# A change to a kernel

A Trainium2 kernel in raw Bass. Each change is traced through the code before it is run; then its result is given, and at the end why.

## The inputs

The reference program's inputs, by name, type and shape:

~~~text
L0_attn_x: float32 [8, 1024, 128]
L0_attn_A_log: float32 [128, 16]
L0_attn_D_param: float32 [128]
L0_attn_Wd: float32 [128, 128]
L0_attn_bd: float32 [128]
L0_attn_WB: float32 [128, 16]
L0_attn_bB: float32 [16]
L0_attn_WC: float32 [128, 16]
L0_attn_bC: float32 [16]
L0_attn_Wr: float32 [128, 4]
L0_attn_br: float32 [4]
L0_attn_up_w: float32 [4, 128, 512]
L0_attn_up_b: float32 [4, 512]
L0_attn_down_w: float32 [4, 512, 128]
L0_attn_down_b: float32 [4, 128]
L0_attn_ln_w: float32 [128]
L0_attn_ln_b: float32 [128]
L0_ffn_w_gate: int32 [384, 128]
L0_ffn_w_up: int32 [384, 128]
L0_ffn_w_down: int32 [128, 384]
~~~

## The kernel

This version passes the check below. Parts that the changes do not touch are left out, as marked.

~~~python
from contextlib import ExitStack
import numpy as np
import concourse.bass as bass
from concourse import mybir
F32 = mybir.dt.float32
# ... lines 6 to 11 stand in the diff
NB, L, D = 8, 1024, 128
S = 16
E, F = 4, 512
NF = F // 128
H = 384
NH = H // 128
HALF = 512
NJ = HALF // 128
EPS = 1e-5
INV127 = 1.0 / 127.0
CLIP_B, CLIP_H = 2.0, 100.0
# ... lines 23 to 89 stand in the diff
        before, count = 0, None
        per = {"P": 0, "B": 0, "C": 0}
        for t in PE_STEPS:
            n = sum(x == bank for x in banks_of(t[2:]))
            per[t[1]] += n
            if t[1:] == (stage, *task):
                count = before + k + 1
            if self.runs[t[1]]:
# ... lines 98 to 104 stand in the diff
        def sb(name, shape, dt=F32):
            return ctx.enter_context(nc.sbuf_tensor(name, shape, dt))
        def pb(name, shape, dt=F32):
            return ctx.enter_context(nc.psum_tensor(name, shape, dt))
        def sem(name):
# ... lines 110 to 117 stand in the diff
        a_sb = sb("a_sb", [D, S])
        a_max = sb("a_max", [D, 1])
# ... lines 120 to 126 stand in the diff
        lnb_sb = sb("lnb_sb", [128, D])
        ident_wr = sb("ident_wr", [128, DE])
        ident = ident_wr[:, 0:D]
# ... lines 130 to 136 stand in the diff
        xT_sb = sb("xT_sb", [D, L])
        zb = sb("zb", [D, L])
# ... lines 139 to 153 left out
        delta = sb("delta", [D, L])
        dx = sb("dx", [D, L])
        x_again = sb("x_again", [D, L])
        decay = sb("decay", [D, NDECAY, L])
        inp = sb("inp", [D, L])
        state = sb("state", [D, L])
        prod = sb("prod", [D, NPROD, L])
# ... lines 161 to 174 stand in the diff
        x1h = sb("x1h", [D, HALF], F32R)
        x1l = sb("x1l", [D, HALF], F32R)
        hh = sb("hh", [128, NH, HALF])
        x2 = sb("x2", [128, 2, NJ, D])
# ... lines 179 to 181 left out
        rstd = sb("rstd", [128, 2, NJ])
# ... lines 183 to 188 stand in the diff
        filled = {n: sem(f"filled_{n}") for n in bank}
# ... lines 190 to 196 stand in the diff
        consts_ready = sem("consts_ready")
# ... lines 198 to 200 left out
        out_done = [sem(f"out_done{c}") for c in range(2)]
# ... lines 202 to 207 left out
        x_scaled = sem("x_scaled")
# ... lines 209 to 220 left out
        slow_steps = sem("slow_steps")
# ... lines 222 to 227 stand in the diff
        rstd_steps = sem("rstd_steps")
        normed = [sem(f"normed{c}") for c in range(2)]
# ... lines 230 to 241 stand in the diff
        def half(t, c):
            return t[:, c * HALF:(c + 1) * HALF]
        def by_token(n):
            return bank[n][:, :].rearrange("p (j d) -> p j d", j=NJ)
        block = ctx.enter_context(nc.Block())
        @block.sync
        def _(sp_):
            sp_.dma_start(xT_sb[:, :], xT[0]).then_inc(xT_in, 16)
            for dst, src in (
                (wd_sb[:, :], wd), (wbc_sb[:, :], wbc), (ident, ident_c), (bd_sb[:, :], bd), (bbc_sb[:, :], bbc),
# ... lines 252 to 277 stand in the diff
                    sp_.dma_start(xT_sb[:, :], xT[b]).then_inc(xT_in, 16)
                if it.runs["A"]:
                    b = it.b["A"]
# ... lines 281 to 301 stand in the diff
            def scan_operand(it, s, which):
                b = it.b["A"]
                ps, ready, used = (psB, b_ready, state_ready) if which == 0 else (psC, c_ready, prod_ready)
                wait(pe, used, S * b + s)
# ... lines 306 to 310 left out
            def fill(it, name, stage, task, k=0):
                wait(pe, drained[name], it.fills(name, stage, task, k) - 1)
            def run(it, stage, name, *args):
# ... lines 314 to 344 left out
                if name == "y_turn":
                    wait(pe, added, S * (b + 1))
                    for n, (j0, j1) in enumerate(Y_GROUPS):
                        t = banks[n]
                        fill(it, t, stage, task, n // 2)
                        for j in range(j0, j1):
# ... lines 351 to 377 stand in the diff
                    wait(pe, normed[c], 3 * b + 2)
                    fill(it, "T", stage, task)
                    for j in range(NJ):
                        mm = pe.transpose(bank["T"][:, j * 128:(j + 1) * 128], x1[:, c, j, :], ident)
# ... lines 382 to 388 stand in the diff
                        fill(it, u, stage, task, n // 2)
                        pe.matmul(bank[u][:, :], w[:, m * 128:(m + 1) * 128], x1h[:, :], start=True, stop=False)
                        pe.matmul(bank[u][:, :], w[:, m * 128:(m + 1) * 128], x1l[:, :], start=False, stop=True
                                  ).then_inc(filled[u], 1)
# ... lines 393 to 422 left out
        def _(act):
# ... lines 424 to 428 left out
            def run(it, stage, name, *args):
# ... lines 430 to 470 left out
                if name == "decay":
                    for s in range(*args):
                        if s == 0:
                            act.wait_ge(delta_next, b + 1)
                        wait(act, state_ready, S * b + s - NDECAY + 1)
# ... lines 476 to 498 stand in the diff
                    nc.scalar.activation(x1h[:, :], bank["T"][:, :], ACT.Copy).then_inc(x_high[c], 1)
                if name == "norm":
                    c, n = args
                    src, dst = ((moe, moe), (attn, x1), (x2, x2))[n]
                    act.wait_ge(rstd_ready[c], 3 * b + n + 1)
                    for j in range(NJ):
# ... lines 505 to 510 stand in the diff
                        u, nth = f"U{m % 2}", m // 2
                        act.wait_ge(filled[u], it.fills(u, stage, ("ff_up", c), nth))
                        nc.scalar.activation(hh[:, m, :], bank[u][:, :], ACT.Silu, scale=INV127
                                             ).then_inc(drained[u], 1)
# ... lines 515 to 522 left out
        def _(dve):
            v = nc.vector
            steps = [0]
            def setup(ins):
# ... lines 527 to 533 stand in the diff
            setup(v.memset(limits[:, 0:2], SAFE_B))
            setup(v.memset(limits[:, 2:3], SAFE_H))
            dve.wait_ge(first_in, 16 * FIRST)
# ... lines 537 to 540 left out
            setup(v.tensor_reduce(a_max[:, :], a_sb[:, :], X, ALU.max))
# ... lines 542 to 563 stand in the diff
                dve.wait_ge(x_again_in, 16 * (b + 1))
                v.tensor_tensor(inp[:, :], delta[:, :], psB[:, :], ALU.mult).then_inc(slow_steps, 1)
# ... lines 566 to 587 left out
            def run(it, stage, name, *args):
# ... lines 589 to 591 left out
                    v.tensor_reduce(bmax[:, :], bank["T"][:, 0:64 * NJ].rearrange("p (j s) -> p j s", s=32)[:, :, 0:S],
                                    X, ALU.max, apply_absolute_value=True).then_inc(drained["T"], 1)
# ... lines 594 to 607 left out
                    v.tensor_tensor_reduce(half(bnd, c), half(next_delta, c), bank["T"][:, :], 1.0, 0.0,
                                           ALU.mult, ALU.max, peak[:, c:c + 1]).then_inc(drained["T"], 1)
                if name == "majorant":
# ... lines 611 to 619 left out
                    v.tensor_tensor(over[:, :], peak[:, :], limits[:, :], ALU.is_gt).then_inc(flag_steps, 1)
                if name == "flag":
                    dve.wait_ge(filled["T"], it.fills("T", "P", ("flag",)))
                    v.tensor_reduce(clip_flag[:, :], bank["T"][0:1, 0:3], X, ALU.max).then_inc(drained["T"], 1)
# ... lines 624 to 668 stand in the diff
                        src = attn
                    else:
                        dve.wait_ge(filled["D"], it.fills("D", stage, ("ff_down", c)))
                        wait(dve, out_done[c], 16 * b)
                        v.scalar_tensor_tensor(out=x2[:, c, :, :].rearrange("p j d -> p (j d)"), in0=bank["D"][:, :],
                                               scalar=INV127, in1=x1[:, c, :, :].rearrange("p j d -> p (j d)"),
                                               op0=ALU.mult, op1=ALU.add).then_inc(drained["D"], 1)
# ... lines 676 to 691 left out
                    v.tensor_tensor(x1l[:, :], bank["T"][:, :], x1h[:, :].bitcast(F32), ALU.subtract
                                    ).then_inc(drained["T"], 1)
                if name == "ff_mul":
                    (c,) = args
                    for m in range(NH):
                        gate, up = f"U{m % 2}", f"U{(m + NH) % 2}"
                        dve.wait_ge(drained[gate], it.fills(gate, stage, ("ff_up", c), m // 2))
                        dve.wait_ge(filled[up], it.fills(up, stage, ("ff_up", c), (m + NH) // 2))
                        v.scalar_tensor_tensor(out=hh[:, m, :], in0=bank[up][:, :], scalar=INV127, in1=hh[:, m, :],
                                               op0=ALU.mult, op1=ALU.mult).then_inc(drained[up], 1)
            def body(it):
# ... lines 703 to 708 stand in the diff
                    v.tensor_tensor(dx[:, :], next_delta[:, :], xT_sb[:, :], ALU.mult).then_inc(dx_ready, 1)
# ... lines 710 to 748 left out
        def _(pool):
            g = nc.gpsimd
            def run(it, stage, name, *args):
# ... lines 752 to 757 left out
                if name == "bound_input":
                    pool.wait_ge(x_scaled, 2 * b + 1)
# ... lines 760 to 778 stand in the diff
                    wait(pool, normed[c], 3 * b + n)
# ... lines 780 to 798 left out
            def body(it):
# ... lines 800 to 804 left out
                for s in range(S):
                    for t in it.tasks(POOL_STEPS, 2 * s):
                        run(it, *t)
                    if it.runs["A"]:
                        pool.wait_ge(prod_ready, S * b + s + 1)
                        if s == 0:
# ... lines 811 to 817 stand in the diff
                        run(it, *t)
            iterate(pool, body)
def kernel(**inputs):
# ... lines 821 to 827 left out
    bcb = np.concatenate([a["attn_bB"], a["attn_bC"]])
# ... lines 829 to 842 stand in the diff
    }
    nc = bacc.Bacc("TRN2", target_bir_lowering=False, num_devices=1)
    feed, args = {}, []
    for name, v in arrays.items():
        v = np.ascontiguousarray(v)
        feed[f"in_{name}"] = v
        args.append(nc.dram_tensor(f"in_{name}", v.shape, mybir.dt.from_np(v.dtype), kind="ExternalInput").ap())
# ... lines 850 to 853 left out
~~~

## The check

Each version is built for the chip and then run in the instruction-level simulator with its race detector on. The run must end, and the outputs must be finite and agree with the reference within bounds. A version can fail by a data race, a semaphore race, a deadlock, NaN or inf, wrong values, a read of memory that it has not written, or a refusal by the build. The simulator fills memory that was never written with NaN and refuses most reads of bytes that still belong to an earlier tile. The race detector takes semaphore waits and drains, with what follows from them, as order. Queue order serves between TensorE's matmuls and transposes, except in the row-tile case below; on another engine it does not order a compute instruction's write after an earlier compute instruction's read, whatever the distance. It also counts as data races, when nothing orders them, two engines on one PSUM bank and 32-partition quadrant, reads included; two matmuls from different row tiles of one tiling mode into one bank and quadrant; and two Pool instructions in which different Q7 cores both read or both write the same 16 partitions, the cores being counted from each operand's start partition. A wait on an engine's compute instruction covers its earlier compute instructions. Most reads of SBUF or PSUM bytes last written under another tensor's name are refused, padding included.

## Change 1, to the kernel above

~~~diff
--- before.py
+++ after.py
@@ -6,6 +6,7 @@
 F32R = mybir.dt.float32r
 BF16 = mybir.dt.bfloat16
 I32 = mybir.dt.int32
+U32 = mybir.dt.uint32
 ALU = mybir.AluOpType
 ACT = mybir.ActivationFunctionType
 X = mybir.AxisListType.X
@@ -23,67 +24,79 @@
 SAFE_B, SAFE_H = 1.98, 90.0
 NDECAY = 8
 NPROD = 4
-FIRST, LATE = 8, 8
-SETUP_IDENTITY, SETUP = 7, 20
+FIRST, LATE = 8, 6
+SETUP_IDENTITY, SETUP = 7, 12
 Y_GROUPS = [(0, 3), (3, 6), (6, 8)]
 DE = D + E
+ROWS = 128
+NBLK = L // ROWS + E - 1
+GROUPS = [(0, 4), (4, 8), (8, NBLK)]
+NW = 3
+W_DOWN, W_UPB, W_DOWNB = F, 2 * F, 2 * F + NF
+W_COLS = 2 * F + NF + D
 PE_STEPS = [
-    (0, 'C', 'ff_up', 0), (0, 'B', 'y_turn'), (2, 'B', 'up', 0), (3, 'C', 'ff_down', 0),
-    (4, 'B', 'up', 1), (4, 'B', 'down', 0), (6, 'B', 'down', 1), (7, 'B', 'up', 2),
-    (9, 'B', 'up', 3), (10, 'P', 'z'), (11, 'P', 'bc'), (11, 'B', 'down', 2),
-    (13, 'B', 'down', 3), (14, 'P', 'b_turn'), (15, 'C', 'x_turn', 1), (16, 'B', 'up', 4),
-    (17, 'B', 'up', 5), (18, 'C', 'ff_up', 1), (19, 'B', 'down', 4), (20, 'B', 'down', 5),
-    (22, 'C', 'ff_down', 1), (23, 'B', 'up', 6), (24, 'P', 'b_spread', 0), (24, 'B', 'up', 7),
-    (25, 'P', 'b_spread', 1), (26, 'B', 'down', 6), (29, 'B', 'down', 7), (30, 'P', 'flag'),
-    (30, 'B', 'x_turn', 0),
+    (0, 'B', 'y_turn'), (5, 'B', 'rank'), (10, 'P', 'z'), (11, 'P', 'bc'), (13, 'P', 'b_turn'),
+    (14, 'B', 'sort_turn', 0), (14, 'B', 'sort_turn', 1), (15, 'B', 'sort_turn', 2), (15, 'B', 'up', 0),
+    (15, 'C', 'x_turn', 0), (16, 'B', 'up', 1), (16, 'B', 'down', 0), (17, 'B', 'up', 2), (17, 'B', 'down', 1),
+    (17, 'C', 'ff_up', 0), (18, 'B', 'up', 3), (18, 'B', 'down', 2), (19, 'B', 'up', 4), (19, 'B', 'down', 3),
+    (20, 'C', 'ff_down', 0), (20, 'B', 'up', 5), (20, 'B', 'down', 4), (21, 'B', 'up', 6), (21, 'B', 'down', 5),
+    (22, 'C', 'x_turn', 1), (22, 'B', 'up', 7), (22, 'B', 'down', 6), (23, 'C', 'ff_up', 1),
+    (24, 'B', 'up', 8), (24, 'B', 'down', 7), (24, 'P', 'b_spread', 0), (25, 'P', 'b_spread', 1),
+    (25, 'B', 'up', 9), (25, 'B', 'down', 8), (26, 'C', 'ff_down', 1), (26, 'B', 'up', 10), (26, 'B', 'down', 9),
+    (28, 'B', 'down', 10), (30, 'P', 'flag'),
 ]
 ACT_STEPS = [
-    (0, 'C', 'gate', 0), (1, 'B', 'y_copy'), (2, 'B', 'silu', 0), (3, 'B', 'silu', 1),
-    (4, 'B', 'router_exp'), (4, 'C', 'norm', 1, 0), (4, 'A', 'decay', 4, 9), (8, 'B', 'silu', 2), (9, 'B', 'silu', 3),
-    (9, 'C', 'norm', 0, 2), (10, 'P', 'z_copy'), (11, 'C', 'norm', 1, 1), (11, 'A', 'decay', 9, 12), (12, 'P', 'bc_copy'), (12, 'P', 'softplus'),
-    (14, 'P', 'bc_mid'), (15, 'C', 'x_high', 1), (16, 'B', 'silu', 4), (17, 'B', 'silu', 5),
-    (18, 'C', 'gate', 1), (19, 'B', 'norm', 0, 0), (19, 'A', 'decay', 12, 16), (23, 'B', 'silu', 6), (24, 'B', 'silu', 7),
-    (24, 'C', 'norm', 1, 2), (24, 'P', 'x_scaled'), (25, 'P', 'decay_bound'), (26, 'B', 'norm', 0, 1),
-    (26, 'P', 'decay', 0, 4), (30, 'B', 'x_high', 0),
+    (1, 'B', 'y_copy'), (3, 'B', 'router_exp'), (4, 'A', 'decay', 4, 9), (10, 'P', 'z_copy'),
+    (11, 'C', 'norm', 0, 0), (11, 'A', 'decay', 9, 12), (12, 'P', 'bc_copy'), (12, 'P', 'softplus'),
+    (13, 'P', 'bc_mid'), (14, 'C', 'norm', 1, 0), (14, 'B', 'sort_copy', 0), (15, 'B', 'sort_copy', 1),
+    (15, 'C', 'norm', 0, 1), (15, 'B', 'sort_copy', 2), (15, 'B', 'silu', 0), (16, 'C', 'x_high', 0),
+    (16, 'B', 'silu', 1), (17, 'B', 'silu', 2), (17, 'C', 'gate', 0), (18, 'B', 'silu', 3),
+    (19, 'B', 'silu', 4), (19, 'A', 'decay', 12, 16), (20, 'B', 'silu', 5), (20, 'C', 'norm', 1, 1),
+    (21, 'B', 'silu', 6), (22, 'C', 'x_high', 1), (22, 'B', 'silu', 7), (22, 'C', 'norm', 0, 2),
+    (23, 'C', 'gate', 1), (24, 'P', 'x_scaled'), (24, 'B', 'silu', 8), (25, 'B', 'silu', 9),
+    (25, 'P', 'decay_bound'), (26, 'B', 'silu', 10), (26, 'P', 'decay', 0, 4), (28, 'C', 'norm', 1, 2),
 ]
 DVE_STEPS = [
-    (0, 'C', 'ff_mul', 0), (2, 'B', 'router_shift'), (2, 'C', 'stats', 1, 0),
-    (4, 'C', 'ff_sum', 0), (5, 'B', 'router_pick'), (5, 'B', 'weigh', 0),
-    (7, 'B', 'weigh', 1), (8, 'C', 'stats', 1, 1), (14, 'B', 'weigh', 2), (14, 'B', 'weigh', 3), (15, 'P', 'b_max'),
-    (16, 'B', 'stats', 0, 0), (16, 'C', 'x_low', 1), (17, 'P', 'bc_low'), (19, 'C', 'ff_mul', 1), (20, 'P', 'delta'), (20, 'B', 'weigh', 4), (21, 'B', 'stats', 0, 1),
-    (21, 'B', 'weigh', 5), (22, 'C', 'ff_sum', 1), (24, 'P', 'bound', 0),
-    (26, 'P', 'bound', 1), (28, 'B', 'weigh', 6), (28, 'P', 'majorant'),
-    (30, 'B', 'weigh', 7), (30, 'P', 'flag'), (31, 'B', 'x_low', 0),
+    (2, 'B', 'router_shift'), (4, 'B', 'router_pick'), (6, 'B', 'slots'),
+    (10, 'C', 'combine', 0), (10, 'C', 'stats', 0, 0), (13, 'C', 'combine', 1), (13, 'C', 'stats', 1, 0),
+    (14, 'P', 'b_max'), (14, 'C', 'stats', 0, 1), (16, 'C', 'x_low', 0), (17, 'P', 'bc_low'),
+    (17, 'B', 'result', 0), (18, 'C', 'ff_mul', 0), (18, 'B', 'result', 1), (19, 'B', 'result', 2),
+    (19, 'C', 'stats', 1, 1), (20, 'B', 'result', 3), (20, 'P', 'delta'),
+    (21, 'C', 'ff_sum', 0), (21, 'B', 'result', 4), (22, 'B', 'result', 5), (22, 'C', 'x_low', 1), (23, 'B', 'result', 6),
+    (24, 'C', 'ff_mul', 1), (24, 'B', 'result', 7), (24, 'P', 'bound', 0), (26, 'P', 'bound', 1),
+    (26, 'B', 'result', 8), (27, 'C', 'ff_sum', 1), (27, 'B', 'result', 9), (28, 'P', 'majorant'),
+    (29, 'B', 'result', 10), (30, 'P', 'flag'),
 ]
 POOL_STEPS = [
-    (2, 'C', 'rstd', 1, 0), (5, 'C', 'affine', 1), (5, 'C', 'rstd', 0, 2), (7, 'B', 'mix', 0),
-    (7, 'B', 'mix', 1), (10, 'C', 'rstd', 1, 1), (12, 'P', 'bc_rest'), (14, 'B', 'mix', 2),
-    (14, 'B', 'mix', 3), (17, 'B', 'rstd', 0, 0), (19, 'B', 'affine', 0), (21, 'C', 'rstd', 1, 2),
-    (21, 'B', 'mix', 4), (23, 'B', 'mix', 5), (24, 'B', 'rstd', 0, 1), (25, 'P', 'bound_input'),
-    (28, 'B', 'mix', 6), (30, 'B', 'mix', 7),
+    (2, 'C', 'gather', 0), (2, 'C', 'gather', 1), (3, 'C', 'gather', 2), (3, 'C', 'gather', 3),
+    (4, 'C', 'gather', 4), (4, 'C', 'gather', 5), (5, 'C', 'gather', 6), (5, 'C', 'gather', 7),
+    (7, 'B', 'scatter', 0), (7, 'B', 'scatter', 1), (8, 'B', 'scatter', 2), (8, 'B', 'scatter', 3),
+    (9, 'B', 'scatter', 4), (9, 'B', 'scatter', 5), (10, 'B', 'scatter', 6), (10, 'B', 'scatter', 7),
+    (11, 'C', 'rstd', 0, 0), (12, 'C', 'affine', 0), (12, 'P', 'bc_rest'), (14, 'C', 'rstd', 1, 0),
+    (15, 'C', 'rstd', 0, 1), (16, 'C', 'affine', 1), (20, 'C', 'rstd', 1, 1), (21, 'C', 'rstd', 0, 2),
+    (25, 'P', 'bound_input'), (28, 'C', 'rstd', 1, 2),
 ]
 def banks_of(task):
     name = task[0]
     if name in ("z", "bc"):
         return ["U0", "U1"]
     if name == "up":
-        return ["U0", "U1"] * (NF // 2)
+        return [f"U{task[1] % 2}"]
     if name == "ff_up":
         return ["U0", "U1"] * NH
     if name == "y_turn":
         return ["T", "D", "T"]
-    if name == "down":
-        return ["T"] if task[1] in (0, 3, 5) else ["D"]
+    if name in ("down", "sort_turn"):
+        return ["T"] if task[1] % 2 else ["D"]
     return ["D"] if name == "ff_down" else ["T"]
 class Iteration:
     def __init__(self, i):
-        full = not isinstance(i, int)
         offset = {"P": 1, "A": 0, "B": -1, "C": -2}
         self.b, self.runs, self.ran = {}, {}, {}
         for stage, d in offset.items():
             self.b[stage] = i + d
-            self.runs[stage] = full or 0 <= i + d < NB
-            self.ran[stage] = i + d if full else min(max(i + d, 0), NB)
+            self.runs[stage] = 0 <= i + d < NB
+            self.ran[stage] = min(max(i + d, 0), NB)
     def tasks(self, steps, step):
         return [t[1:] for t in steps if t[0] == step and self.runs[t[1]]]
     def fills(self, bank, stage=None, task=(), k=0):
@@ -98,7 +111,7 @@
                 before += n
         assert count is not None or stage is None
         return sum(per[s] * self.ran[s] for s in per) + (count or 0)
-def ssm_moe_ffn_kernel(nc, xT, x, a_log, d_param, wd, bd, wbc, bbc, wr, br, up_w, up_b, down_w, down_b,
+def ssm_moe_ffn_kernel(nc, xT, x, a_log, d_param, wd, bd, wbc, bbc, wr, br, w_pack, aux,
                        ln_w, ln_b, wg, wu, wdn, ident_c, sel_c, rev_c, out):
     ctx = ExitStack()
     with ctx:
@@ -110,8 +123,6 @@
             return ctx.enter_context(nc.semaphore(name))
         wd_sb = sb("wd_sb", [D, D])
         wbc_sb = sb("wbc_sb", [D, 128])
-        up_sb = sb("up_sb", [D, E, F])
-        down_sb = sb("down_sb", [128, E * NF, D])
         wg_sb = sb("wg_sb", [D, H], F32R)
         wu_sb = sb("wu_sb", [D, H], F32R)
         wdn_sb = sb("wdn_sb", [128, NH, D])
@@ -120,7 +131,7 @@
         dpar = sb("dpar", [D, 1])
         bd_sb = sb("bd_sb", [D, 1])
         bbc_sb = sb("bbc_sb", [128, 1])
-        upb_sb = sb("upb_sb", [128, E * NF])
+        aux_sb = sb("aux_sb", [128, 128 + L // ROWS + NBLK])
         br_sb = sb("br_sb", [128, E])
         rev_sb = sb("rev_sb", [128, E])
         lnw_sb = sb("lnw_sb", [128, D])
@@ -130,7 +141,9 @@
         identb = sb("identb", [128, 128], BF16)
         selcol = sb("selcol", [128, 2 * S])
         sel = sb("sel", [128, 2 * S, 128], BF16)
-        bias_down = sb("bias_down", [128, E, NJ, D], BF16)
+        lower = sb("lower", [128, 128], BF16)
+        onesb = sb("onesb", [128, 128], BF16)
+        ones_e = sb("ones_e", [128, E])
         ones_col = sb("ones_col", [128, 1])
         minus_half = sb("minus_half", [128, NJ])
         limits = sb("limits", [128, 3])
@@ -161,14 +174,26 @@
         yacc = sb("yacc", [D, L])
         y = sb("y", [D, L])
         xt = sb("xt", [128, 2, NJ, D])
-        ytok = sb("ytok", [128, 2 * NJ, DE])
+        ytok = sb("ytok", [128, 2, 2 * NJ, DE])
         rs = sb("rs", [128, 2 * NJ, E])
         ex = sb("ex", [128, 2 * NJ, E])
-        rsmall = sb("rsmall", [128, 4, 2 * NJ])
+        rsmall = sb("rsmall", [128, 3, 2 * NJ])
+        top_w = sb("top_w", [128, 2, 2 * NJ])
         rcode = sb("rcode", [128, 2 * NJ, E])
-        top_w = sb("top_w", [128, 2 * NJ, E])
-        hid = sb("hid", [128, 2, NF, HALF])
-        weighed = sb("weighed", [128, 2, NJ, D])
+        chosen = sb("chosen", [128, 2 * NJ, E], BF16)
+        over_size = sb("over_size", [128, E, L // ROWS])
+        n_blocks = sb("n_blocks", [128, E])
+        first_block = sb("first_block", [128, 1 + E])
+        place = sb("place", [128, 2 * NJ, E])
+        passed = sb("passed", [1, NBLK, E - 1])
+        slot = sb("slot", [128, 2, 2 * NJ], I32)
+        block_expert = sb("block_expert", [1, 2, NBLK], I32)
+        weights = sb("weights", [128, NW, W_COLS])
+        y_sorted = sb("y_sorted", [128, NBLK, D])
+        yT_sorted = sb("yT_sorted", [D, NBLK, ROWS])
+        hid = sb("hid", [128, 2, NF, ROWS])
+        result = sb("result", [128, NBLK, D])
+        chosen_out = sb("chosen_out", [128, 2 * NJ, D])
         moe = sb("moe", [128, 2, NJ, D])
         attn = sb("attn", [128, 2, NJ, D])
         x1 = sb("x1", [128, 2, NJ, D])
@@ -183,6 +208,8 @@
         minus_mean = sb("minus_mean", [128, 2, NJ])
         shift = sb("shift", [128, 2, NJ])
         minus_one = sb("minus_one", [128, NJ])
+        rows_in = nc.dram_tensor("rows_in", (NBLK * ROWS, D), F32, kind="Internal").ap()
+        rows_out = nc.dram_tensor("rows_out", (NBLK * ROWS, D), F32, kind="Internal").ap()
         psB = pb("psB", [D, L])
         psC = pb("psC", [D, L])
         bank = {n: pb("ps" + n, [128, HALF]) for n in ("U0", "U1", "D", "T")}
@@ -190,7 +217,7 @@
         drained = {n: sem(f"drained_{n}") for n in bank}
         first_in = sem("first_in")
         consts_in = sem("consts_in")
-        bias_rows_in = sem("bias_rows_in")
+        zeroed = sem("zeroed")
         ff_in = sem("ff_in")
         setup_dve = sem("setup_dve")
         setup_act = sem("setup_act")
@@ -222,6 +249,17 @@
         stats_local = sem("stats_local")
         router_steps = sem("router_steps")
         router_exp = sem("router_exp")
+        chosen_ready = sem("chosen_ready")
+        slot_steps = sem("slot_steps")
+        slots_ready = sem("slots_ready")
+        blocks_ready = sem("blocks_ready")
+        scattered = sem("scattered")
+        sorted_in = [sem(f"sorted_in{g}") for g in range(len(GROUPS))]
+        turned = sem("turned")
+        weights_in = [sem(f"weights_in{n}") for n in range(NW)]
+        result_ready = sem("result_ready")
+        stored = sem("stored")
+        gathered = sem("gathered")
         mixed = sem("mixed")
         stats_steps = [sem(f"stats_steps{c}") for c in range(2)]
         rstd_ready = [sem(f"rstd_ready{c}") for c in range(2)]
@@ -230,12 +268,12 @@
         affine_steps = [sem(f"affine_steps{c}") for c in range(2)]
         x_high = [sem(f"x_high{c}") for c in range(2)]
         def wait(eng, s, value):
-            if not isinstance(value, int) or value > 0:
+            if value > 0:
                 eng.wait_ge(s, value)
         def first_scan(it):
-            return isinstance(it.b["A"], int) and it.b["A"] == 0
+            return it.b["A"] == 0
         def first_moe(it):
-            return isinstance(it.b["B"], int) and it.b["B"] == 0
+            return it.b["B"] == 0
         def iterate(eng, body):
             for i in range(-1, NB + 2):
                 body(Iteration(i))
@@ -252,26 +290,43 @@
                 (a_sb[:, :], a_log), (dpar[:, :], d_param), (selcol[:, :], sel_c),
             ):
                 sp_.dma_start(dst, src).then_inc(first_in, 16)
-            stage = hid[:, 0, :, :].rearrange("p n t -> p (n t)").bitcast(I32)
+            stage = prod[:, 0:2, :].rearrange("p n t -> p (n t)").bitcast(I32)
             for k, w in enumerate((wg, wu, wdn)):
                 dst = stage[:, k * H:(k + 1) * H]
                 if k == 2:
                     dst = dst.rearrange("p (m d) -> p m d", m=NH)
                     w = w.rearrange("(m p) d -> p m d", p=128)
                 sp_.dma_start(dst, w).then_inc(ff_in, 16)
-            sp_.wait_ge(setup_dve, 1)
-            for row in (0, 64, 96):
-                sp_.dma_start(y[row:row + 1, 0:E * D], down_b).then_inc(bias_rows_in, 16)
             for dst, src in (
                 (ident_wr[:, D:DE], wr), (rev_sb[:, :], rev_c.to_broadcast([128, E])),
                 (br_sb[:, :], br.to_broadcast([128, E])),
                 (lnw_sb[:, :], ln_w.to_broadcast([128, D])), (lnb_sb[:, :], ln_b.to_broadcast([128, D])),
-                (upb_sb[:, :], up_b), (up_sb[:, :, :], up_w.rearrange("e d f -> d e f")),
-                (down_sb[:, :, :], down_w.rearrange("e (n p) d -> p (e n) d", p=128)),
+                (aux_sb[:, :], aux),
             ):
                 sp_.dma_start(dst, src).then_inc(consts_in, 16)
+            sp_.wait_ge(setup_dve, 1)
+            zeros = moe[:, :, :, :].rearrange("p c j d -> p (c j) d")
+            for k0, k1 in ((0, 8), (8, NBLK)):
+                sp_.dma_start(rows_in.rearrange("(k p) d -> p k d", p=ROWS)[:, k0:k1, :], zeros[:, 0:k1 - k0, :]
+                              ).then_inc(zeroed, 16)
+            def load_weights(b, k):
+                q = NBLK * b + k
+                if k == 0:
+                    sp_.wait_ge(blocks_ready, b + 1)
+                wait(sp_, result_ready, q - NW + 1)
+                e = sp_.value_load(block_expert[0:1, b % 2, k:k + 1], min_val=0, max_val=E - 1)
+                sp_.dma_start(weights[:, q % NW, :], w_pack[bass.ds(e, 1), :, :].rearrange("o p w -> p (o w)")
+                              ).then_inc(weights_in[q % NW], 16)
+            def store(b, g):
+                k0, k1 = GROUPS[g]
+                sp_.wait_ge(result_ready, NBLK * b + k1)
+                if g == 0:
+                    wait(sp_, stored, 16 * len(GROUPS) * b)
+                    wait(sp_, gathered, 16 * 2 * NJ * b)
+                sp_.dma_start(rows_out.rearrange("(k p) d -> p k d", p=ROWS)[:, k0:k1, :], result[:, k0:k1, :]
+                              ).then_inc(stored, 16)
             def body(it):
-                if it.runs["P"] and not (isinstance(it.b["P"], int) and it.b["P"] == 0):
+                if it.runs["P"] and it.b["P"] > 0:
                     b = it.b["P"]
                     wait(sp_, x_scaled, 2 * b)
                     wait(sp_, dx_ready, b)
@@ -281,21 +336,31 @@
                     wait(sp_, prod_ready, S * b)
                     wait(sp_, x_again_in, 16 * b)
                     sp_.dma_start(x_again[:, :], xT[b]).then_inc(x_again_in, 16)
-                if it.runs["B"]:
-                    b = it.b["B"]
+                if it.runs["C"]:
+                    b = it.b["C"]
                     for c in range(2):
                         wait(sp_, affine_steps[c], 3 * b)
                         sp_.dma_start(xt[:, c, :, :], x[b].rearrange("(c j p) d -> c p j d", p=128, c=2)[c]
                                       ).then_inc(xt_in[c], 16)
-                if it.runs["C"]:
-                    b = it.b["C"]
-                    for c in range(2):
-                        wait(sp_, normed[c], 3 * b + 3)
-                        sp_.dma_start(out[b].rearrange("(c j p) d -> c p j d", p=128, c=2)[c], x2[:, c, :, :]
-                                      ).then_inc(out_done[c], 16)
+                if it.runs["B"]:
+                    b = it.b["B"]
+                    for k in range(NW):
+                        load_weights(b, k)
+                    sp_.wait_ge(scattered, 16 * 2 * NJ * (b + 1))
+                    wait(sp_, turned, len(GROUPS) * b)
+                    for g, (k0, k1) in enumerate(GROUPS):
+                        sp_.dma_start(y_sorted[:, k0:k1, :], rows_in.rearrange("(k p) d -> p k d", p=ROWS)[:, k0:k1, :]
+                                      ).then_inc(sorted_in[g], 16)
+                    for k in range(NW, NBLK):
+                        load_weights(b, k)
+                        if k == NW + 3:
+                            store(b, 0)
+                    store(b, 1)
+                    store(b, 2)
             iterate(sp_, body)
             for c in range(2):
                 sp_.wait_ge(out_done[c], 16 * NB)
+            sp_.wait_ge(stored, 16 * len(GROUPS) * NB)
             sp_.wait_ge(x_again_in, 16 * NB)
         @block.tensor
         def _(pe):
@@ -351,27 +416,51 @@
                             mm = pe.matmul(bank[t][:, (j - j0) * DE:(j - j0 + 1) * DE],
                                            y[:, j * 128:(j + 1) * 128], ident_wr[:, :], start=True, stop=True)
                         mm.then_inc(filled[t], 1)
+                if name == "rank":
+                    pe.wait_ge(chosen_ready, b + 1)
+                    fill(it, "T", stage, task)
+                    one_hot = chosen[:, :, :].rearrange("p j e -> p (j e)")
+                    n = 2 * NJ * E
+                    pe.matmul(bank["T"][:, 0:n], lower[:, :], one_hot, start=True, stop=False, skip_group_check=True)
+                    for r in range(1, 2 * NJ):
+                        pe.matmul(bank["T"][:, r * E:n], onesb[:, :], one_hot[:, 0:n - r * E], start=False,
+                                  stop=False, skip_group_check=True)
+                    for j in range(2 * NJ):
+                        mm = pe.matmul(bank["T"][:, n:n + E], onesb[:, :], chosen[:, j, :], start=False,
+                                       stop=(j == 2 * NJ - 1), skip_group_check=True)
+                    mm.then_inc(filled["T"], 1)
+                if name == "sort_turn":
+                    (g,) = args
+                    (t,) = banks
+                    pe.wait_ge(sorted_in[g], 16 * (b + 1))
+                    fill(it, t, stage, task)
+                    k0, k1 = GROUPS[g]
+                    for k in range(k0, k1):
+                        mm = pe.transpose(bank[t][:, (k - k0) * ROWS:(k - k0 + 1) * ROWS], y_sorted[:, k, :], ident)
+                    mm.then_inc(filled[t], 1)
                 if name == "up":
-                    c, e = divmod(args[0], E)
+                    (k,) = args
+                    (u,) = banks
+                    q = NBLK * b + k
+                    pe.wait_ge(weights_in[q % NW], 16 * (q // NW + 1))
+                    g = [k0 <= k < k1 for k0, k1 in GROUPS].index(True)
+                    pe.wait_ge(turned, len(GROUPS) * b + g + 1)
+                    fill(it, u, stage, task)
                     for f in range(NF):
-                        fill(it, banks[f], stage, task, f // 2)
-                        pe.matmul(bank[banks[f]][:, :], up_sb[:, e, f * 128:(f + 1) * 128], half(y, c),
-                                  start=True, stop=True).then_inc(filled[banks[f]], 1)
+                        mm = pe.matmul(bank[u][:, f * ROWS:(f + 1) * ROWS], weights[:, q % NW, f * 128:(f + 1) * 128],
+                                       yT_sorted[:, k, :], start=True, stop=True)
+                    mm.then_inc(filled[u], 1)
                 if name == "down":
-                    k = args[0]
-                    e = k % E
-                    d = banks[0]
+                    (k,) = args
+                    (d,) = banks
+                    q = NBLK * b + k
+                    u = f"U{k % 2}"
                     fill(it, d, stage, task)
-                    pe.matmul(bank[d][:, :], sel[:, 0, :],
-                              bias_down[:, e, :, :].rearrange("p j d -> p (j d)"), start=True, stop=False,
-                              skip_group_check=True)
-                    for u in ("U0", "U1"):
-                        wait(pe, drained[u], it.fills(u, "B", ("up", k), 1))
-                    for j in range(NJ):
-                        for f in range(NF):
-                            mm = pe.matmul(bank[d][:, j * 128:(j + 1) * 128],
-                                           hid[:, k % 2, f, j * 128:(j + 1) * 128], down_sb[:, e * NF + f, :],
-                                           start=False, stop=(f == NF - 1), skip_group_check=True)
+                    pe.wait_ge(drained[u], it.fills(u, "B", ("up", k)))
+                    for f in range(NF):
+                        mm = pe.matmul(bank[d][:, 0:D], hid[:, k % 2, f, :],
+                                       weights[:, q % NW, W_DOWN + f * D:W_DOWN + (f + 1) * D],
+                                       start=(f == 0), stop=(f == NF - 1))
                     mm.then_inc(filled[d], 1)
                 if name == "x_turn":
                     (c,) = args
@@ -382,7 +471,7 @@
                     mm.then_inc(filled["T"], 1)
                 if name == "ff_up":
                     (c,) = args
-                    wait(pe, drained["T"], it.fills("T", stage, ("x_turn", c)) if c else it.fills("T"))
+                    pe.wait_ge(drained["T"], it.fills("T", stage, ("x_turn", c)))
                     for n in range(2 * NH):
                         w, m = (wg_sb, wu_sb)[n // NH], n % NH
                         u = banks[n]
@@ -476,23 +565,34 @@
                         nc.scalar.activation(decay[:, s % NDECAY, :], next_delta[:, :], ACT.Exp, scale=a_sb[:, s:s + 1]
                                              ).then_inc(decay_ready, 1)
                 if name == "y_copy":
-                    wait(act, mixed, 8 * b)
+                    wait(act, mixed, 2 * (b - 1))
                     for n, (j0, j1) in enumerate(Y_GROUPS):
                         t = banks_of(("y_turn",))[n]
                         act.wait_ge(filled[t], it.fills(t, "B", ("y_turn",), n // 2))
-                        nc.scalar.activation(ytok[:, j0:j1, :].rearrange("p j d -> p (j d)"),
+                        nc.scalar.activation(ytok[:, b % 2, j0:j1, :].rearrange("p j d -> p (j d)"),
                                              bank[t][:, 0:(j1 - j0) * DE], ACT.Copy).then_inc(drained[t], 1)
                 if name == "router_exp":
-                    act.wait_ge(router_steps, 9 * b + 3)
+                    act.wait_ge(router_steps, 7 * b + 3)
                     nc.scalar.activation(ex[:, :, :], rs[:, :, :], ACT.Exp).then_inc(router_exp, 1)
+                if name == "sort_copy":
+                    (g,) = args
+                    (t,) = banks_of(("sort_turn", g))
+                    k0, k1 = GROUPS[g]
+                    act.wait_ge(filled[t], it.fills(t, "B", ("sort_turn", g)))
+                    wait(act, result_ready, NBLK * b)
+                    ins = nc.scalar.activation(yT_sorted[:, k0:k1, :].rearrange("p k t -> p (k t)"),
+                                               bank[t][:, 0:(k1 - k0) * ROWS], ACT.Copy).then_inc(drained[t], 1)
+                    act.wait_ge(drained[t], it.fills(t, "B", ("sort_turn", g)))
+                    act.sem_inc(turned, 1)
                 if name == "silu":
-                    k = args[0]
+                    (k,) = args
+                    q = NBLK * b + k
+                    u = f"U{k % 2}"
+                    act.wait_ge(filled[u], it.fills(u, "B", ("up", k)))
                     for f in range(NF):
-                        u = banks_of(("up", k))[f]
-                        act.wait_ge(filled[u], it.fills(u, "B", ("up", k), f // 2))
-                        nc.scalar.activation(hid[:, k % 2, f, :], bank[u][:, :], ACT.Silu,
-                                             bias=upb_sb[:, (k % E) * NF + f:(k % E) * NF + f + 1]
-                                             ).then_inc(drained[u], 1)
+                        ins = nc.scalar.activation(hid[:, k % 2, f, :], bank[u][:, f * ROWS:(f + 1) * ROWS], ACT.Silu,
+                                                   bias=weights[:, q % NW, W_UPB + f:W_UPB + f + 1])
+                    ins.then_inc(drained[u], 1)
                 if name == "x_high":
                     (c,) = args
                     act.wait_ge(filled["T"], it.fills("T", stage, ("x_turn", c)))
@@ -505,6 +605,10 @@
                         ins = nc.scalar.activation(dst[:, c, j, :], src[:, c, j, :], ACT.Identity,
                                                    bias=shift[:, c, j:j + 1], scale=rstd[:, c, j:j + 1])
                     ins.then_inc(normed[c], 1)
+                    if n == 2:
+                        act.wait_ge(normed[c], 3 * b + 3)
+                        act.dma_start(out[b].rearrange("(c j p) d -> c p j d", p=128, c=2)[c], x2[:, c, :, :]
+                                      ).then_inc(out_done[c], 16)
                 if name == "gate":
                     (c,) = args
                     for m in range(NH):
@@ -527,7 +631,7 @@
                 steps[0] += 1
                 ins.then_inc(setup_dve, 1)
                 dve.wait_ge(setup_dve, steps[0])
-            setup(v.memset(y[:, 0:E * D], 0.0))
+            setup(v.memset(moe[:, :, :, :], 0.0))
             setup(v.memset(ones_col[:, :], 1.0))
             setup(v.memset(minus_half[:, :], -0.5))
             setup(v.memset(minus_one[:, :], -1.0))
@@ -542,22 +646,13 @@
             v.memset(peak[:, :], 0.0).then_inc(consts_ready, 1)
             dve.wait_ge(consts_ready, 2)
             dve.wait_ge(ff_in, 48)
-            stage = hid[:, 0, :, :].rearrange("p n t -> p (n t)").bitcast(I32)
+            stage = prod[:, 0:2, :].rearrange("p n t -> p (n t)").bitcast(I32)
             setup(v.tensor_copy(wg_sb[:, :], stage[:, 0:H]))
             setup(v.tensor_copy(wu_sb[:, :], stage[:, H:2 * H]))
             setup(v.tensor_copy(wdn_sb[:, :, :].rearrange("p m d -> p (m d)"), stage[:, 2 * H:3 * H]))
-            dve.wait_ge(bias_rows_in, 48)
-            row = y[:, 0:E * D]
-            part = weighed[:, 0, :, :].rearrange("p j d -> p (j d)")[:, 0:E * D // 2].bitcast(BF16)
-            setup(v.tensor_copy(part, row))
-            setup(v.tensor_tensor(row[64:128, :], row[64:128, :], part[64:128, :], ALU.subtract))
-            setup(v.tensor_copy(part[64:128, :], row[64:128, :]))
-            setup(v.tensor_tensor(part[96:128, :], row[96:128, :], part[96:128, :], ALU.subtract))
-            for j in range(NJ):
-                setup(v.tensor_copy(bias_down[:, :, j, :], part.rearrange("p (e d) -> p e d", e=E)))
             assert steps[0] == SETUP
-            def wide(t, n, d):
-                return t.rearrange("p (n o) -> p n o", o=1).to_broadcast([128, n, d])
+            def wide(t, n, d, partitions=128):
+                return t.rearrange("p (n o) -> p n o", o=1).to_broadcast([partitions, n, d])
             def fast_input(s):
                 v.tensor_tensor(psB[:, :], dx[:, :], psB[:, :], ALU.mult).then_inc(inp_ready, 1)
             def slow_input(b, s):
@@ -624,45 +719,86 @@
                     dve.wait_ge(drained["T"], it.fills("T", "P", ("flag",)))
                 if name == "router_shift":
                     dve.wait_ge(drained["T"], it.fills("T", "B", ("y_turn",), 1))
-                    v.tensor_tensor(rs[:, :, :], ytok[:, :, D:DE],
+                    v.tensor_tensor(rs[:, :, :], ytok[:, b % 2, :, D:DE],
                                     br_sb[:, :].rearrange("p (o e) -> p o e", o=1).to_broadcast([128, 2 * NJ, E]),
                                     ALU.add).then_inc(router_steps, 1)
-                    dve.wait_ge(router_steps, 9 * b + 1)
+                    dve.wait_ge(router_steps, 7 * b + 1)
                     v.tensor_reduce(rsmall[:, 0, :], rs[:, :, :], X, ALU.max).then_inc(router_steps, 1)
-                    dve.wait_ge(router_steps, 9 * b + 2)
+                    dve.wait_ge(router_steps, 7 * b + 2)
                     v.tensor_tensor(rs[:, :, :], rs[:, :, :], wide(rsmall[:, 0, :], 2 * NJ, E), ALU.subtract
                                     ).then_inc(router_steps, 1)
-                    dve.wait_ge(router_steps, 9 * b + 3)
+                    dve.wait_ge(router_steps, 7 * b + 3)
                     v.scalar_tensor_tensor(out=rcode[:, :, :], in0=rs[:, :, :], scalar=0.0,
                                            in1=rev_sb[:, :].rearrange("p (o e) -> p o e", o=1).to_broadcast([128, 2 * NJ, E]),
                                            op0=ALU.is_equal, op1=ALU.mult).then_inc(router_steps, 1)
                 if name == "router_pick":
-                    dve.wait_ge(router_steps, 9 * b + 4)
+                    dve.wait_ge(router_steps, 7 * b + 4)
                     v.tensor_reduce(rsmall[:, 1, :], rcode[:, :, :], X, ALU.max).then_inc(router_steps, 1)
+                    dve.wait_ge(router_steps, 7 * b + 5)
+                    v.tensor_tensor(chosen[:, :, :], rcode[:, :, :], wide(rsmall[:, 1, :], 2 * NJ, E), ALU.is_equal
+                                    ).then_inc(chosen_ready, 1)
                     dve.wait_ge(router_exp, b + 1)
                     v.tensor_reduce(rsmall[:, 2, :], ex[:, :, :], X, ALU.add).then_inc(router_steps, 1)
-                    dve.wait_ge(router_steps, 9 * b + 6)
-                    v.reciprocal(rsmall[:, 3, :], rsmall[:, 2, :]).then_inc(router_steps, 1)
-                    v.tensor_tensor(top_w[:, :, :], rcode[:, :, :], wide(rsmall[:, 1, :], 2 * NJ, E), ALU.is_equal
-                                    ).then_inc(router_steps, 1)
-                    dve.wait_ge(router_steps, 9 * b + 8)
-                    v.tensor_tensor(top_w[:, :, :], top_w[:, :, :], wide(rsmall[:, 3, :], 2 * NJ, E), ALU.mult
-                                    ).then_inc(router_steps, 1)
-                if name == "weigh":
-                    k = args[0]
-                    c, e = divmod(k, E)
+                    dve.wait_ge(router_steps, 7 * b + 6)
+                    v.reciprocal(top_w[:, b % 2, :], rsmall[:, 2, :]).then_inc(router_steps, 1)
+                if name == "slots":
+                    n = 2 * NJ * E
+                    t = bank["T"]
+                    sizes = aux_sb[:, 128:128 + L // ROWS]
+                    numbers = aux_sb[0:1, 128 + L // ROWS:128 + L // ROWS + NBLK]
+                    dve.wait_ge(filled["T"], it.fills("T", "B", ("rank",)))
+                    v.tensor_tensor(over_size[:, :, :], wide(t[:, n:n + E], E, L // ROWS),
+                                    sizes.rearrange("p (o k) -> p o k", o=1).to_broadcast([128, E, L // ROWS]),
+                                    ALU.is_gt).then_inc(slot_steps, 1)
+                    dve.wait_ge(slot_steps, 5 * b + 1)
+                    v.tensor_reduce(n_blocks[:, :], over_size[:, :, :], X, ALU.add).then_inc(slot_steps, 1)
+                    dve.wait_ge(slot_steps, 5 * b + 2)
+                    v.tensor_tensor_scan(first_block[:, 1:1 + E], ones_e[:, :], n_blocks[:, :], 0.0, ALU.mult, ALU.add
+                                         ).then_inc(slot_steps, 1)
+                    dve.wait_ge(slot_steps, 5 * b + 3)
+                    v.scalar_tensor_tensor(out=place[:, :, :],
+                                           in0=first_block[:, 0:E].rearrange("p (o e) -> p o e", o=1
+                                                                             ).to_broadcast([128, 2 * NJ, E]),
+                                           scalar=float(ROWS), in1=t[:, 0:n].rearrange("p (j e) -> p j e", e=E),
+                                           op0=ALU.mult, op1=ALU.add).then_inc(drained["T"], 1)
+                    v.tensor_tensor(passed[:, :, :], wide(numbers, NBLK, E - 1, 1),
+                                    first_block[0:1, 1:E].rearrange("p (o e) -> p o e", o=1
+                                                                    ).to_broadcast([1, NBLK, E - 1]),
+                                    ALU.is_ge).then_inc(slot_steps, 1)
+                    dve.wait_ge(drained["T"], it.fills("T", "B", ("rank",)))
+                    v.tensor_tensor(place[:, :, :], place[:, :, :], chosen[:, :, :], ALU.mult).then_inc(slot_steps, 1)
+                    dve.wait_ge(slot_steps, 5 * b + 4)
+                    with nc.allow_low_precision(reason="whole numbers"):
+                        v.tensor_reduce(block_expert[:, b % 2, :], passed[:, :, :], X, ALU.add
+                                        ).then_inc(blocks_ready, 1)
+                        dve.wait_ge(slot_steps, 5 * b + 5)
+                        v.tensor_reduce(slot[:, b % 2, :], place[:, :, :], X, ALU.add).then_inc(slots_ready, 1)
+                if name == "result":
+                    (k,) = args
+                    q = NBLK * b + k
                     (d,) = banks_of(("down", k))
                     dve.wait_ge(filled[d], it.fills(d, "B", ("down", k)))
-                    dve.wait_ge(router_steps, 9 * (b + 1))
-                    wait(dve, mixed, 8 * b + k - 1)
-                    v.tensor_tensor(weighed[:, k % 2, :, :], by_token(d),
-                                    top_w[:, c * NJ:(c + 1) * NJ, e:e + 1].to_broadcast([128, NJ, D]), ALU.mult
+                    wait(dve, stored, 16 * len(GROUPS) * b)
+                    v.tensor_tensor(result[:, k, :], bank[d][:, 0:D], weights[:, q % NW, W_DOWNB:W_DOWNB + D], ALU.add
                                     ).then_inc(drained[d], 1)
+                    dve.wait_ge(drained[d], it.fills(d, "B", ("down", k)))
+                    dve.sem_inc(result_ready, 1)
+                if name == "combine":
+                    (c,) = args
+                    dve.wait_ge(gathered, 16 * 2 * NJ * (b + 1))
+                    dve.wait_ge(router_steps, 7 * (b + 1))
+                    wait(dve, affine_steps[c], 3 * b)
+                    for j in range(NJ):
+                        n = c * NJ + j
+                        ins = v.scalar_tensor_tensor(out=moe[:, c, j, :], in0=chosen_out[:, n, :],
+                                                     scalar=top_w[:, b % 2, n:n + 1], in1=ytok[:, b % 2, n, 0:D],
+                                                     op0=ALU.mult, op1=ALU.add)
+                    ins.then_inc(mixed, 1)
                 if name in ("stats", "ff_sum"):
                     c = args[0]
                     n = 2 if name == "ff_sum" else args[1]
                     if n == 0:
-                        dve.wait_ge(mixed, 8 * b + 4 * (c + 1))
+                        dve.wait_ge(mixed, 2 * b + c + 1)
                         src = moe
                     elif n == 1:
                         dve.wait_ge(affine_steps[c], 3 * (b + 1))
@@ -703,6 +839,10 @@
                 b = it.b["A"]
                 if first_moe(it):
                     dve.wait_ge(consts_in, 16 * LATE)
+                    v.memset(first_block[:, 0:1], 0.0)
+                    v.memset(ones_e[:, :], 1.0)
+                    v.memset(onesb[:, :], 1.0)
+                    v.tensor_copy(lower[:, :], aux_sb[:, 0:128])
                 if it.runs["A"]:
                     dve.wait_ge(parts_ready, b + 1)
                     v.tensor_copy(bc_parts[:, :], parts[:, :]).then_inc(bc_parts_ready, 1)
@@ -760,19 +900,26 @@
                     for c in range(2):
                         pool.wait_ge(drained["T"], it.fills("T", "P", ("b_spread", c)))
                         g.tensor_tensor(half(bnd, c), half(bnd, c), half(x_abs, c), ALU.mult).then_inc(bnd_ready, 1)
-                if name == "mix":
-                    k = args[0]
-                    c, e = divmod(k, E)
-                    dst = moe[:, c, :, :]
-                    (d,) = banks_of(("down", k))
-                    pool.wait_ge(drained[d], it.fills(d, "B", ("down", k)))
-                    if e == 0:
-                        wait(pool, affine_steps[c], 3 * b)
-                        pool.wait_ge(drained["T"], it.fills("T", "B", ("y_turn",), 1))
-                    wait(pool, mixed, 8 * b + k)
-                    g.tensor_tensor(dst, ytok[:, c * NJ:(c + 1) * NJ, 0:D] if e == 0 else dst,
-                                    weighed[:, k % 2, :, :], ALU.add
-                                    ).then_inc(mixed, 1)
+                if name == "scatter":
+                    (n,) = args
+                    if n == 0:
+                        pool.wait_ge(zeroed, 32)
+                        pool.wait_ge(slots_ready, b + 1)
+                        for t in ("T", "D"):
+                            pool.wait_ge(drained[t], it.fills(t, "B", ("y_turn",), 1 if t == "T" else 0))
+                        for m in range(len(GROUPS)):
+                            wait(pool, sorted_in[m], 16 * b)
+                        wait(pool, scattered, 16 * 2 * NJ * b)
+                    g.indirect_dma_start(rows_in, bass.IndirectOffsetOnAxis(slot[:, b % 2, n:n + 1].bitcast(U32), 0),
+                                         ytok[:, b % 2, n, 0:D], None).then_inc(scattered, 16)
+                if name == "gather":
+                    (n,) = args
+                    if n == 0:
+                        pool.wait_ge(stored, 16 * len(GROUPS) * (b + 1))
+                        wait(pool, mixed, 2 * b)
+                    g.indirect_dma_start(chosen_out[:, n, :], None, rows_out,
+                                         bass.IndirectOffsetOnAxis(slot[:, b % 2, n:n + 1].bitcast(U32), 0)
+                                         ).then_inc(gathered, 16)
                 if name == "rstd":
                     c, n = args
                     pool.wait_ge(stats_steps[c], 6 * b + 2 * n + 2)
@@ -811,7 +958,8 @@
                             pool.wait_ge(x_scaled, 2 * (b + 1))
                         wait(pool, added, S * b + s)
                         if s == S - 1 and it.runs["B"]:
-                            pool.wait_ge(filled["U1"], it.fills("U1", "B", ("up", 7), 1))
+                            pool.wait_ge(filled["T"], it.fills("T", "B", ("y_turn",), 1))
+                            pool.wait_ge(filled["D"], it.fills("D", "B", ("y_turn",)))
                         g.tensor_tensor((y if s == S - 1 else yacc)[:, :], prod[:, s % NPROD, :],
                                         (xD if s == 0 else yacc)[:, :], ALU.add).then_inc(added, 1)
                     for t in it.tasks(POOL_STEPS, 2 * s + 1):
@@ -829,14 +977,24 @@
     sel = np.zeros((128, 2 * S), np.float32)
     for row in (0, 64, 96):
         sel[row:row + 2 * S] = np.eye(2 * S, dtype=np.float32)
+    up_w, down_w = a["attn_up_w"], a["attn_down_w"]
+    w_pack = np.concatenate([
+        up_w, down_w.reshape(E, NF, 128, D).transpose(0, 2, 1, 3).reshape(E, 128, NF * D),
+        a["attn_up_b"].reshape(E, NF, 128).transpose(0, 2, 1),
+        np.broadcast_to(a["attn_down_b"].reshape(E, 1, D), (E, 128, D)),
+    ], axis=2)
+    aux = np.concatenate([
+        np.triu(np.ones((128, 128), np.float32), 1),
+        np.broadcast_to(np.arange(L // ROWS, dtype=np.float32) * ROWS, (128, L // ROWS)),
+        np.broadcast_to(np.arange(NBLK, dtype=np.float32), (128, NBLK)),
+    ], axis=1)
     arrays = {
         "xT": x.transpose(0, 2, 1), "x": x, "a_log": a["attn_A_log"], "d_param": a["attn_D_param"].reshape(D, 1),
         "wd": a["attn_Wd"], "bd": a["attn_bd"].reshape(D, 1),
         "wbc": np.concatenate([wb, wc, none, wb, wc, wb, wc], axis=1),
         "bbc": np.concatenate([bcb, pad, bcb, bcb]).reshape(128, 1),
-        "wr": a["attn_Wr"], "br": a["attn_br"].reshape(1, E), "up_w": a["attn_up_w"],
-        "up_b": a["attn_up_b"].reshape(E * NF, 128).T, "down_w": a["attn_down_w"],
-        "down_b": a["attn_down_b"].reshape(1, E * D), "ln_w": a["attn_ln_w"].reshape(1, D),
+        "wr": a["attn_Wr"], "br": a["attn_br"].reshape(1, E), "w_pack": w_pack, "aux": aux,
+        "ln_w": a["attn_ln_w"].reshape(1, D),
         "ln_b": a["attn_ln_b"].reshape(1, D), "wg": a["ffn_w_gate"].T, "wu": a["ffn_w_up"].T,
         "wdn": a["ffn_w_down"].T, "ident": np.eye(128, dtype=np.float32), "sel": sel,
         "rev": np.arange(E, 0, -1, dtype=np.float32).reshape(1, E),
~~~

### Trace

1. Hunks in order.
- Constants: `LATE` 6, `SETUP` 12, `ROWS`=128, `NBLK`=8+4-1=11, three `GROUPS`, `NW`=3, `W_COLS`=1156; four new step tables; `banks_of` for `up`, `down`, `sort_turn`.
- `Iteration`: integer-only.
- Buffers: up/down weights, biases and `weighed` go; `weights`, `y_sorted`, `yT_sorted`, `result`, `chosen_out`, `slot`, `block_expert`, DRAM `rows_in` and `rows_out` come; `ytok` and `top_w` get two slots.
- Semaphores: `zeroed`, `chosen_ready`, `slot_steps`, `slots_ready`, `blocks_ready`, `scattered`, `sorted_in`, `turned`, `weights_in`, `result_ready`, `stored`, `gathered`.
- SP: staging through `prod`, zeroing, dynamic weight loads, stores. PE: `rank`, `sort_turn`, new `up`/`down`. ACT: `sort_copy`, new `silu`, output DMA. DVE: `slots`, `result`, `combine`. Pool: `scatter`, `gather`. Host: `w_pack`, `aux`.

2. Setup counts. The removed DVE block had four ops plus NJ=4 copies, so 20-8=12 matches `assert steps[0] == SETUP`. The late list holds ident_wr, rev, br, lnw, lnb and aux: six, `LATE`=6. The staging slice of `prod` has 2048 words and 3*384=1152 are used; each copy is waited on by `setup`.

3. Space. Removed: 8192+8192+64+4096+16384+4096 bytes and small change. Added: 4224 (ytok), 13872 (weights), 5632 three times, 4096 twice, about 1.8 KB of small tiles. Growth is about 4 KB. The total cannot be formed because tile lines are left out. PSUM stays 2+2+4 banks.

4. Are the zeros safe in `moe`? DVE's first setup op fills it; SP waits `setup_dve` 1 and writes blocks 0..7 and 8..10 of `rows_in`. The first rewrite of `moe` is `combine`, behind `gathered`, `stored`, results, `sorted_in`, `scattered`, and the scatter waits `zeroed` 32. All 1408 rows are defined before a load reads padding.

5. Routing arithmetic. `lower` is strictly upper triangular as lhsT, so out[m] counts k<m; shifted `onesb` matmuls add earlier token columns. `start=True` clears the bank's bits and sets columns 0..31. Columns 32..35 then have clear bits, so the j=0 total overwrites and later ones add, as the Trainium skill's PSUM page states for matmuls without `first_mm`. `n_blocks` counts k with total > 128k, i.e. ceil(total/128), summing to at most 11. The scan with ones gives starts in blocks. `place` = start*128 + rank, masked, summed into `slot`. `block_expert` counts starts at or below k for experts 1..3, so 0..3: within the load's bounds.

6. Counters. `router_steps`: four in `router_shift`, then max, sum and reciprocal: 7, matching every `7 * b`. `chosen` goes to `chosen_ready`. `slot_steps`: over_size, n_blocks, scan, passed, masked place: 5; waits at +1, +2, +3, +4, +5 each follow their writer. `mixed` is 2 per batch.

7. Do `lower`, `onesb`, `ones_e` and `first_block[:,0:1]` reach readers without an increment? They are issued at i=1 after `consts_in`, before the router ops. PE waits on the later DVE op behind `chosen_ready`, which covers earlier ones; the scan and `place` follow `slot_steps` waits.

8. DVE rewrites after reads. `passed` at b+1 follows the reduce of b with no direct wait. The `result` tasks between contain `dve.wait_ge(drained[d], ...)` on later DVE ops, which covers that reduce. `place` and `chosen` likewise.

9. Weights ring. Slot q%3 is reloaded after `result_ready` q-2, the count once result q-3 is done. For q=3 that is 1: result 0, which follows down 0, silu 0 and up 0. Values 16*(q//3+1) wait for one DMA in flight per semaphore. `value_load` for k=0 follows `blocks_ready`; `block_expert[b%2]` is rewritten at b+2, after weights of b arrived.

10. `hid` has two slots. silu k+2 waits for up k+2's fill. PE order is up1, down0, up2, down1, ff_up0, up3, down2, ... and at the end up10 after down8. So down k precedes up k+2 on PE, and the filled wait covers that read.

11. Deadlock by hand, steps 15 to 21. sort_turn 2 needs D from sort_copy 0; x_turn 0 needs T from sort_copy 1; down 0 needs D from sort_copy 2, ahead of silu 0 on ACT. down 1 needs T from x_low 0 (DVE 16). ff_up 0 needs silu 2 and silu 1, both ahead of gate 0. up 3 needs result 0 and ff_mul 0, in that DVE order. ff_down 0 needs result 2 (19). down 4 needs ff_sum 0, placed before result 4. No cycle.

12. Steps 22 to 30. x_turn 1 needs result 5, ahead of x_low 1. down 7 needs x_low 1; b_spread 0 needs result 7, ahead of bound 0; b_spread 1 needs bound 0. ff_down 1 needs result 8, ahead of ff_sum 1; down 10 needs ff_sum 1; down 9 needs bound 1; flag needs result 9. Each producer sits earlier on its queue.

13. Does SP block anyone? It issues xT, x_again and xt first, then waits on stage B. Load 6 needs result 3; `store(b, 0)` then needs result 3 too. Its `gathered` 128*b wait is met by Pool's gathers at steps 2 to 5, which need only the previous iteration's stores. SP's last store needs result 10 at DVE step 29.

14. Buffers between stages. `ytok[b%2]`: `mixed` 2*(b-1) means combine b-2 has read it, and that combine followed gather, hence the scatter. `yT_sorted` waits `result_ready` 11*b; `y_sorted` waits `turned` 3*b. Scatter b waits `sorted_in` 16*b and `scattered` 128*b. `rows_out` and `result` wait on `stored` and `gathered`. Pool's final write of `y` now waits both y_turn banks, replacing the `up 7` wait.

15. The eight scatters of a batch have no mutual order. Do they touch the same bytes? Slots are unique: rank is exclusive within an expert and blocks are disjoint. Whether a detector would take the whole of `rows_in` per DMA is not stated by the Trainium skill.

16. Output DMA moved to ACT: it waits `normed[c]` 3*b+3, and ff_sum waits `out_done` 16*b. The rest of `stats`, `rstd` and `affine` is left out; their printed waits are per half and suit the new order, 0 before 1. Pack offsets 512, 1024, 1028, 1156 match the host concatenation, and argument order matches the dict.

17. Weighing: no fault follows from the printed lines. The riskiest access is the unordered scatter into `rows_in`, closed by unique slots and the `scattered` total; next come unseen space and shared counters in omitted lines. The forecast is a pass.

Verdict before the run: it passes the check (chance of passing: 75 in 100).

### Result

The version passed the check. It also gave the right result on a Trainium2 chip.

## Why change 1 passed

A near version deadlocked:

~~~text
DeadlockException: Deadlock detected!
simulate(): machine quiescent with 17 timeline(s) still parked — deadlock:
  core 0 I-16467: parked on SemWait { wait: SyncWait { sync_type: semaphore, id: 160, ant_name: Some("stats_steps0"), wait_mode: sem_ge_imm, wait_value: Some(6), wait_reg: None }, receive_overhead_ns: 8 }
  core 0 I-2309: parked on SemWait { wait: SyncWait { sync_type: semaphore, id: 106, ant_name: Some("drained_D"), wait_mode: sem_ge_imm, wait_value: Some(15), wait_reg: None }, receive_overhead_ns: 12 }
[cut]
~~~

From that version to this one:

~~~diff
--- before.py
+++ after.py
@@ -62,6 +62,6 @@
     (14, 'P', 'b_max'), (14, 'C', 'stats', 0, 1), (16, 'C', 'x_low', 0), (17, 'P', 'bc_low'),
     (17, 'B', 'result', 0), (18, 'C', 'ff_mul', 0), (18, 'B', 'result', 1), (19, 'B', 'result', 2),
-    (19, 'C', 'stats', 1, 1), (20, 'B', 'result', 3), (20, 'P', 'delta'), (21, 'B', 'result', 4),
-    (21, 'C', 'ff_sum', 0), (22, 'B', 'result', 5), (22, 'C', 'x_low', 1), (23, 'B', 'result', 6),
+    (19, 'C', 'stats', 1, 1), (20, 'B', 'result', 3), (20, 'P', 'delta'),
+    (21, 'C', 'ff_sum', 0), (21, 'B', 'result', 4), (22, 'B', 'result', 5), (22, 'C', 'x_low', 1), (23, 'B', 'result', 6),
     (24, 'C', 'ff_mul', 1), (24, 'B', 'result', 7), (24, 'P', 'bound', 0), (26, 'P', 'bound', 1),
     (26, 'B', 'result', 8), (27, 'C', 'ff_sum', 1), (27, 'B', 'result', 9), (28, 'P', 'majorant'),
~~~

The riskiest place is the order of `'ff_sum', 0` and `'result', 4` on VectorE, since both empty bank D. On the PE queue `'ff_down', 0` fills D and `'down', 4` follows with `fill(it, d, stage, task)`, which waits for the previous drain.

The code gives D nine fills per stage B batch (one `y_turn`, two `sort_turn`, six `down`). At i=2, stage B runs batch 1 and stage C batch 0. `ff_down 0` is then fill 9+6=15 and `down 4` is fill 16, so `down 4` waits for `drained_D` 15. Only `ff_sum 0` supplies that increment.

The near version put `result 4` first. It waits on `filled["D"]` 16, which `down 4` must give, while `ff_sum 0` sits behind it on the same queue. That is a cycle. The message shows `drained_D` parked at 15 (likely `down 4`) and `stats_steps0` parked at 6 (likely `rstd 0, 2` of batch 0, since 6*0+2*2+2=6, whose statistics `ff_sum 0` starts). The VectorE wait itself is not among the printed lines.

The deciding rule comes from the code: on one bank, the drains must stand on their queue in the order of the fills. Here `(21, 'C', 'ff_sum', 0), (21, 'B', 'result', 4)` keeps it.

The trace in hindsight. The forecast was right. Step 11 decided it: "down 4 needs ff_sum 0, placed before result 4" is exactly the order that the near version reversed. Recounting the setup total, space, `router_steps`, `slot_steps`, weight ring and store counts found no false number. Only step 13's "need only the previous iteration's stores" says too much: the gathers also have `wait(pool, mixed, 2 * b)`, which the previous iteration's `combine` tasks meet, so its conclusion stands. Step 17 named the scatter as the riskiest access; the near run shows the bank D order as a place that did break.

The pass settles, for the simulator, step 15's doubt about one whole-tensor conflict between the scatters, and step 3's unformed space total for the build. Step 16 rested partly on left-out lines of `stats`, `rstd` and `affine`. The separate chip run gave the right result.

To carry over. When step tables are reordered so that several stages share a PSUM bank, list the bank's fills in PE order and check that the draining tasks on each engine's queue stand in that same order, with real counts for an iteration where all the stages run.
